# A change to a kernel

A Trainium2 kernel in Tile for eight cores. Each change is traced through the code before it is run; then its result is given, and at the end why.

## The inputs

From the reference program:

~~~python
kernel_name = 'mk_recurrent_d1_jaxref_r8_b58ba0'
_drawn_inputs = setup_float32
def setup_float32(seed: int=0):
    np.random.seed(seed)
    _w = jnp.asarray
    def _L0_attn_setup():
        import jax, jax.numpy as jnp
        import numpy as np
        EMBED_DIM = 256
        NUM_HEADS = 32
        HEAD_DIM = EMBED_DIM // NUM_HEADS
        BATCH = 2
        SEQ_LEN = 256
        key = jax.random.key(0)
        ks = jax.random.split(key, 5)
        scale = 1.0 / np.sqrt(EMBED_DIM)
        x = jax.random.normal(ks[0], (BATCH, SEQ_LEN, EMBED_DIM), dtype=jnp.float32)
        Wq = jax.random.normal(ks[1], (EMBED_DIM, EMBED_DIM), dtype=jnp.float32) * scale
        Wk = jax.random.normal(ks[2], (EMBED_DIM, EMBED_DIM), dtype=jnp.float32) * scale
        Wv = jax.random.normal(ks[3], (EMBED_DIM, EMBED_DIM), dtype=jnp.float32) * scale
        Wo = jax.random.normal(ks[4], (EMBED_DIM, EMBED_DIM), dtype=jnp.float32) * scale
        return {'x': x, 'Wq': Wq, 'Wk': Wk, 'Wv': Wv, 'Wo': Wo}
    _L0_attn_in = _L0_attn_setup()
    def _L0_ffn_setup():
        import jax, jax.numpy as jnp
        import numpy as np
        N_GROUP = 8
        TOPK_GROUP = 3
        TOP_K = 6
        ROUTED_SCALE = 1.0
        key = jax.random.key(0)
        ks = jax.random.split(key, 8)
        B, S, H, I, E = (2, 256, 256, 128, 32)
        SI = 2 * I
        s = 0.02
        return {'hidden_states': jax.random.normal(ks[0], (B, S, H), jnp.float32), 'gate_weight': jax.random.normal(ks[1], (E, H), jnp.float32) * s, 'w1': jax.random.normal(ks[2], (E, I, H), jnp.float32) * s, 'w2': jax.random.normal(ks[3], (E, H, I), jnp.float32) * s, 'w3': jax.random.normal(ks[4], (E, I, H), jnp.float32) * s, 'sw1': jax.random.normal(ks[5], (SI, H), jnp.float32) * s, 'sw2': jax.random.normal(ks[6], (H, SI), jnp.float32) * s, 'sw3': jax.random.normal(ks[7], (SI, H), jnp.float32) * s}
    _L0_ffn_in = _L0_ffn_setup()
    _d = {'L0_attn_x': _L0_attn_in['x'], 'L0_attn_Wq': _L0_attn_in['Wq'], 'L0_attn_Wk': _L0_attn_in['Wk'], 'L0_attn_Wv': _L0_attn_in['Wv'], 'L0_attn_Wo': _L0_attn_in['Wo'], 'L0_ffn_gate_weight': _L0_ffn_in['gate_weight'], 'L0_ffn_w1': _L0_ffn_in['w1'], 'L0_ffn_w2': _L0_ffn_in['w2'], 'L0_ffn_w3': _L0_ffn_in['w3'], 'L0_ffn_sw1': _L0_ffn_in['sw1'], 'L0_ffn_sw2': _L0_ffn_in['sw2'], 'L0_ffn_sw3': _L0_ffn_in['sw3']}
    _x0 = _d['L0_attn_x']
    _d['L0_attn_x'] = jax.random.normal(jax.random.fold_in(jax.random.key(0), 1), (8, 512, 256), dtype=_x0.dtype)
    del _x0
    return _d
def setup_float32(seed=0):
    import zlib
    import numpy as np
    out = dict(_drawn_inputs(seed))
    spreads = {}
    factors = {'L0_attn_Wq': 7.196,
     'L0_attn_Wk': 7.267,
     'L0_attn_Wv': 7.167,
     'L0_attn_Wo': 7.189,
     'L0_ffn_gate_weight': 8.0,
     'L0_ffn_w1': 8.0,
     'L0_ffn_w2': 8.0,
     'L0_ffn_w3': 8.0,
     'L0_ffn_sw1': 7.606,
     'L0_ffn_sw2': 7.551,
     'L0_ffn_sw3': 7.53}
    for name, (base, spread) in spreads.items():
        noise = np.random.default_rng([zlib.crc32(name.encode()), seed]).standard_normal(out[name].shape)
        drawn = base * np.exp(spread * noise) if base else spread * noise
        out[name] = jnp.asarray(drawn.astype(out[name].dtype))
    for name, factor in factors.items():
        out[name] = (out[name] * factor).astype(out[name].dtype)
    return out
def setup_inputs():
    return {k: jnp.asarray(v).astype(jnp.bfloat16) for k, v in setup_float32(0).items()}
~~~

## The kernel

This version passes the check below.

~~~python
import numpy as np
import concourse.bass as bass
import concourse.tile as tile
from concourse import mybir
from concourse.masks import make_identity, make_upper_triangular
BF = mybir.dt.bfloat16
F32 = mybir.dt.float32
F32R = mybir.dt.float32r
ALU = mybir.AluOpType
ACT = mybir.ActivationFunctionType
X = mybir.AxisListType.X
GROUPS = [list(range(8))]
ALL = ("core_a", "core_b", "hbm")
def input_shard_spec():
    return {
        "L0_attn_x": (ALL, None, None),
        "L0_ffn_sw1": (ALL, None),
        "L0_ffn_sw2": (ALL, None),
        "L0_ffn_sw3": (ALL, None),
        "L0_attn_Wv": (ALL, None),
    }
ENG = mybir.EngineType
NTANH = 3
NDIRECT = 3
CAP = 128
def kernel(tc: tile.TileContext, ins: dict, outs: list) -> None:
    nc = tc.nc
    with tc.manual_schedule(engines={ENG.PE, ENG.Activation, ENG.DVE, ENG.Pool, ENG.SP}):
        _body(tc, nc, ins, outs[0])
def _body(tc, nc, ins, out):
    from contextlib import ExitStack
    x_d = ins["L0_attn_x"]
    act = nc.scalar.activation
    ISC = float(1.0 / np.sqrt(8.0))
    V, P_, T = nc.vector, nc.gpsimd, nc.tensor
    with ExitStack() as st:
        sb = st.enter_context(tc.sbuf_pool(name="sb", bufs=1))
        wk = st.enter_context(tc.sbuf_pool(name="wk", bufs=3))
        dr = st.enter_context(tc.tile_pool(name="dr", bufs=1, space=bass.MemoryType.DRAM))
        ps_m = st.enter_context(tc.psum_pool(name="ps_m", bufs=1))
        ps_h = st.enter_context(tc.psum_pool(name="ps_h", bufs=2))
        ps_y = st.enter_context(tc.psum_pool(name="ps_y", bufs=1))
        def S(name, shape, dt=BF):
            return sb.tile(shape, dt, name=name)
        gw = S("gw", [32, 256])
        xb = S("xb", [128, 4, 256])
        w1n = S("w1n", [128, 4, 256])
        w3n = S("w3n", [128, 4, 256])
        w2n = S("w2n", [128, 4, 2, 128])
        wq, wkk, wo = [S(n, [128, 2, 256]) for n in ("wq", "wkk", "wo")]
        sw1, sw3, sw2, wv = [S(n, [32, 256]) for n in ("sw1", "sw3", "sw2", "wv")]
        ones = S("ones", [128, 128])
        ident = S("ident", [128, 128])
        identr = S("identr", [128, 128], F32R)
        zer = S("zer", [128, 256])
        scr = S("scr", [128, 1], F32)
        epst = S("epst", [128, 1], F32)
        wsend = S("wsend", [128, 4, 768])
        wt = S("wt", [128, 4, 8, 768])
        wall = [wt[:, c] for c in range(4)]
        wa0, wb0 = wt[:, 0, :, 0:512], wt[:, 0, :, 512:768]
        ssend = S("ssend", [128, 8, 32])
        sall = S("sall", [128, 8, 8, 32])
        shT = S("shT", [128, 8, 256])
        s_sb = S("s_sb", [128, 4, 256])
        pieces = [(0, 2), (2, 2)]
        osb = [S(f"osb{i}", [128, n, 256]) for i, (j0, n) in enumerate(pieces)]
        oall = [S(f"oall{i}", [128, 8, n, 256]) for i, (j0, n) in enumerate(pieces)]
        pid = nc.sync.partition_id()
        ld = nc.sync.dma_start
        nc.scalar.dma_start(out=xb[:], in_=x_d[0, :, :].rearrange("(p j) e -> p j e", j=4))
        nc.scalar.dma_start(out=gw[:], in_=ins["L0_ffn_gate_weight"][:, :])
        w1v = ins["L0_ffn_w1"].rearrange("(c r) i h -> i r c h", r=8)[:, bass.ds(pid, 1)].rearrange("i r c h -> i (r c) h")
        w3v = ins["L0_ffn_w3"].rearrange("(c r) i h -> i r c h", r=8)[:, bass.ds(pid, 1)].rearrange("i r c h -> i (r c) h")
        w2v = ins["L0_ffn_w2"].rearrange("(c r) (k p) i -> p r c k i", r=8, p=128)[:, bass.ds(pid, 1)].rearrange("p r c k i -> p (r c) k i")
        def ldw(ld, a, b):
            ld(out=w1n[:, a:b], in_=w1v[:, a:b])
            ld(out=w3n[:, a:b], in_=w3v[:, a:b])
            for e in range(a, b):
                ld(out=w2n[:, e], in_=w2v[:, e])
        def ldk(t, key):
            ld(out=t[:], in_=ins[key].rearrange("(k p) f -> p k f", p=128))
        ldw(ld, 0, 1)
        ldw(ld, 1, 2)
        ldw(ld, 2, 3)
        for t, key in ((sw1, "L0_ffn_sw1"), (sw3, "L0_ffn_sw3"), (sw2, "L0_ffn_sw2"), (wv, "L0_attn_Wv")):
            ld(out=t[:], in_=ins[key][:, :])
        ldk(wkk, "L0_attn_Wk")
        ldk(wq, "L0_attn_Wq")
        cc = st.enter_context(tc.collective(
            replica_groups=GROUPS, shared_outs=[w[:] for w in [wt, sall] + oall], sems=16))
        V.memset(zer[:], 0.0)
        V.memset(scr[:], 1.0)
        V.memset(ones[:], 1.0)
        V.memset(epst[:], 1e-5)
        act(out=scr[:], in_=scr[:], func=ACT.Sqrt)
        make_identity(nc, ident[:])
        tri = S("tri", [128, 128])
        make_upper_triangular(nc, tri[:], diag=False)
        iota = S("iota", [128, 256, 2])
        iota1 = S("iota1", [128, 256])
        P_.iota(iota1[:], pattern=[[1, 256]], base=0, channel_multiplier=0, allow_small_or_imprecise_dtypes=True)
        V.tensor_copy(out=iota[:], in_=iota1[:].unsqueeze(2).to_broadcast([128, 256, 2]))
        P_.tensor_copy(out=identr[:], in_=ident[:])
        slot = S("slot", [128, 1], F32)
        P_.iota(slot[:], pattern=[[0, 1]], base=0, channel_multiplier=1, allow_small_or_imprecise_dtypes=True)
        def warm(n, wps):
            for _ in range(n):
                T.matmul(wps[:], zer[:, 0:128], zer[:], start=True, stop=True)
        rr = [0]
        def hp(shape, dt, name):
            rr[0] += 1
            k = rr[0] % 3
            if k == 0:
                return mp(shape, dt, name)
            return ps_h.tile(shape, dt, name=name, tag=("h1", "h3")[k - 1])
        def cp(eng, o, i):
            if eng is nc.scalar:
                eng.copy(out=o, in_=i)
            else:
                eng.tensor_copy(out=o, in_=i)
        def transposes(blocks, dst, eng, name, alloc=None):
            n = len(blocks)
            w = blocks[0].shape[0]
            p = (alloc or hp)([128, n, w], BF, name)
            for q, b in enumerate(blocks):
                T.transpose(p[:, q, :], b, ident[:w, :w])
            cp(eng, dst, p[:])
        mk = [0, 2]
        def mp(shape, dt, name):
            mk[0] += 1
            if mk[1] == 0:
                return ps_m.tile(shape, dt, name=name, tag="m1")
            if mk[1] == 3:
                return ps_m.tile(shape, dt, name=name, tag="m0") if mk[0] % 2 else ya(shape, dt, name)
            return ps_m.tile(shape, dt, name=name, tag=f"m{mk[0] % mk[1]}")
        def ya(shape, dt, name):
            return ps_y.tile(shape, dt, name=name, tag="ya")
        def yb(shape, dt, name):
            return ps_y.tile(shape, dt, name=name, tag="yb")
        pk = [0]
        def pp(shape, dt, name):
            pk[0] += 1
            return (yb if pk[0] % 2 else mp)(shape, dt, name)
        gT = S("gT", [128, 2, 32])
        xrT = S("xrT", [128, 2, 512])
        for k in range(2):
            transposes([xb[:, j, k * 128 : (k + 1) * 128] for j in range(4)],
                       xrT[:, k, :].rearrange("p (j t) -> p j t", j=4), nc.scalar, f"xrp{k}")
            if k == 0:
                transposes([gw[:, q * 128 : (q + 1) * 128] for q in range(2)], gT[:], nc.scalar, "gTp")
        st6 = S("st6", [128, 4, 6], F32)
        mv = S("mv", [128, 4, 2], F32)
        for j in range(4):
            V.bn_stats(out=st6[:, j, :], in_=xb[:, j, :])
        for j in range(4):
            V.bn_aggr(out=mv[:, j, :], in_=st6[:, j, :])
        rstd = S("rstd", [128, 4], F32)
        std = S("std", [128, 4], F32)
        act(out=std[:], in_=mv[:, :, 1], func=ACT.Sqrt, bias=epst[:])
        def wblocks(c):
            b = [w1n[:, c, k * 128 : (k + 1) * 128] for k in range(2)]
            b += [w3n[:, c, k * 128 : (k + 1) * 128] for k in range(2)]
            return b + [w2n[:, c, k, :] for k in range(2)]
        def weights(c, eng, alloc=None, q0=0):
            transposes(wblocks(c)[q0:], wsend[:, c, q0 * 128 :].rearrange("p (q i) -> p q i", i=128), eng, f"wp{c}", alloc)
        winc = [None] * 6
        def wsendout(c):
            d, src = {0: (wa0, wsend[:, 0, 0:512]), 4: (wb0, wsend[:, 0, 512:768]),
                      5: (sall[:].rearrange("p r q i -> p r (q i)"), ssend[:].rearrange("p q i -> p (q i)"))}.get(
                          c) or (wall[c], wsend[:, c, :])
            winc[c] = cc.remote_dma_broadcast_einops(d, src, remote_sem=cc.sems[c], repeat="R p f -> S p R f")
        def wwait(c):
            dst = {0: wa0, 4: wb0, 5: sall[:]}[c] if c in (0, 4, 5) else wall[c]
            cc.wait_inc(cc.sems[c], winc[c], acquire=[dst])
            if c == 5:
                for a, b in ((0, 4), (6, 8)):
                    P_.tensor_copy(out=shT[:, a:b].rearrange("p q (r i) -> p q r i", r=8),
                                   in_=sall[:, :, a:b].rearrange("p r q i -> p q r i"))
        xc = S("xc", [128, 3, 256], F32)
        P_.tensor_tensor(out=xc[:], in0=xb[:, 1:4, :], in1=mv[:, 1:4, 0:1].to_broadcast([128, 3, 256]),
                         op=ALU.subtract)
        b0 = wblocks(0)
        transposes(b0[:4], wsend[:, 0, 0:512].rearrange("p (q i) -> p q i", q=4), nc.vector, "wp0a")
        transposes(b0[4:], wsend[:, 0, 512:768].rearrange("p (q i) -> p q i", q=2), nc.scalar, "wp0b")
        act(out=scr[:], in_=scr[:], func=ACT.Exp)
        wsendout(0)
        wsendout(4)
        lg_ps = hp([128, 4, 32], F32, "lg_ps")
        gs_ps = yb([128, 1, 32], F32, "gs_ps")
        for k in range(2):
            T.matmul(gs_ps[:, 0, :], ones[:], gT[:, k, :], start=(k == 0), stop=(k == 1))
        for j in range(4):
            for k in range(2):
                T.matmul(lg_ps[:, j, :], xrT[:, k, j * 128 : (j + 1) * 128], gT[:, k, :],
                         start=(k == 0), stop=(k == 1))
        w1_ps = ya([128, 6, 128], BF, "w1_ps")
        for q, b in enumerate(wblocks(1)):
            T.transpose(w1_ps[:, q, :], b, ident[:])
        wps2 = yb([128, 256], F32, "wps2")
        warm(6, wps2)
        V.reciprocal(out=rstd[:], in_=std[:])
        mg = S("mg", [128, 4, 32], F32)
        V.tensor_tensor(out=mg[:], in0=gs_ps[:].to_broadcast([128, 4, 32]),
                        in1=mv[:, :, 0:1].to_broadcast([128, 4, 32]), op=ALU.mult)
        xnb = S("xnb", [128, 4, 256])
        def e_xnb(j):
            V.tensor_scalar(out=xnb[:, j, :], in0=xb[:, j, :], scalar1=mv[:, j, 0:1], scalar2=rstd[:, j : j + 1],
                            op0=ALU.subtract, op1=ALU.mult)
        e_xnb(0)
        nmr = S("nmr", [128, 1], F32)
        V.scalar_tensor_tensor(out=nmr[:], in0=mv[:, 1, 0:1], scalar=-1.0, in1=rstd[:, 1:2], op0=ALU.mult, op1=ALU.mult)
        L = S("L", [128, 4, 32], F32)
        V.tensor_tensor(out=L[:], in0=lg_ps[:], in1=mg[:], op=ALU.subtract)
        xnr = S("xnr", [128, 4, 256], F32R)
        xnT = S("xnT", [128, 2, 512])
        P_.tensor_tensor(out=xnr[:, 1:4, :], in0=xc[:], in1=rstd[:, 1:4].unsqueeze(2).to_broadcast([128, 3, 256]),
                         op=ALU.mult)
        wq32 = S("wq32", [128, 2, 256], F32R)
        wk32 = S("wk32", [128, 2, 256], F32R)
        gm = S("gm", [128, 4, 8], F32)
        V.tensor_reduce(out=gm[:].rearrange("p j g -> p (j g)"),
                        in_=L[:].rearrange("p j (g q) -> p (j g) q", q=4), axis=X, op=ALU.max)
        act(out=xnb[:, 1, :], in_=xb[:, 1, :], func=ACT.Identity, bias=nmr[:], scale=rstd[:, 1:2])
        g8 = S("g8", [128, 4, 8], F32)
        for j in range(4):
            V.max(out=g8[:, j, :], in_=gm[:, j, :])
        ex = S("ex", [128, 4, 32], F32)
        msk = S("msk", [128, 4, 8])
        V.tensor_tensor(out=msk[:], in0=gm[:], in1=g8[:, :, 2:3].to_broadcast([128, 4, 8]), op=ALU.is_ge)
        nb = S("nb", [128, 4], F32)
        V.scalar_tensor_tensor(out=nb[:], in0=g8[:, :, 0], scalar=-1.0, in1=rstd[:], op0=ALU.mult, op1=ALU.mult)
        zz = S("zz", [128, 4], F32)
        rank_ps = ps_m.tile([128, 4, 8], F32, name="rank_ps", tag="m1")
        T.matmul(rank_ps[:].rearrange("p j g -> p (j g)"), tri[:], msk[:].rearrange("p j g -> p (j g)"),
                 start=True, stop=False, skip_group_check=True)
        for j in (1, 3):
            T.matmul(rank_ps[:, j, :], ones[:], msk[:, j - 1, :], start=False, stop=True, skip_group_check=True)
        w2_ps = ps_m.tile([128, 6, 128], BF, name="w2_ps", tag="m0")
        for q, b in enumerate(wblocks(2)):
            T.transpose(w2_ps[:, q, :], b, ident[:])
        for j in range(4):
            act(out=ex[:, j, :], in_=L[:, j, :], func=ACT.Exp, bias=nb[:, j : j + 1], scale=rstd[:, j : j + 1],
                accum_out=zz[:, j : j + 1])
        ind = S("ind", [128, 4, 8], F32)
        V.tensor_tensor(out=ind[:], in0=gm[:], in1=g8[:, :, 2:3].to_broadcast([128, 4, 8]), op=ALU.is_lt)
        ml = S("ml", [128, 4, 32], F32)
        V.scalar_tensor_tensor(
            out=ml[:].rearrange("p j (g q) -> p (j g) q", q=4),
            in0=ind[:].rearrange("p j g -> p (j g)").unsqueeze(2).to_broadcast([128, 32, 4]),
            scalar=-1e30, in1=L[:].rearrange("p j (g q) -> p (j g) q", q=4), op0=ALU.mult, op1=ALU.add)
        posb = S("posb", [128, 2, 8, 2])
        for h in range(2):
            V.scalar_tensor_tensor(out=posb[:, h].rearrange("p g j -> p j g"), in0=ind[:, 2 * h : 2 * h + 2, :],
                                   scalar=1000.0, in1=rank_ps[:, 2 * h : 2 * h + 2, :], op0=ALU.mult, op1=ALU.add)
        Gt = S("Gt", [128, 2, 8, 128, 2])
        Sg = S("Sg", [128, 2, 8, 2, 128])
        pos_d = dr.tile([2, 16, 128], BF, name="pos_d")
        posT = S("posT", [32, 128])
        def e_pos():
            ps = ps_m.tile([32, 128], BF, name="pos_ps", tag="m1")
            T.transpose(ps[:], posb[:].rearrange("p h g j -> p (h g j)"), ident[:])
            V.tensor_copy(out=posT[:], in_=ps[:])
            ld(out=pos_d[:].rearrange("h r t -> (h r) t"), in_=posT[:])
        def pos_all(half, g0=0, g1=8, ld=ld):
            ld(out=Sg[:, half, g0:g1].rearrange("p g j t -> p (g j) t"),
               in_=pos_d[half, 2 * g0 : 2 * g1].partition_broadcast(128))
        def e_Sg(half, g0, g1):
            v = Sg[:, half, g0:g1].rearrange("p g j t -> p (g j t)")
            V.tensor_scalar(out=v, in0=v, scalar1=slot[:, 0:1], scalar2=None, op0=ALU.is_equal)
        def onehots(half, g0, g1):
            V.tensor_tensor(out=Gt[:, half, g0:g1],
                            in0=iota[:, 0:128, :].unsqueeze(1).to_broadcast([128, g1 - g0, 128, 2]),
                            in1=posb[:, half, g0:g1, :].unsqueeze(2).to_broadcast([128, g1 - g0, 128, 2]),
                            op=ALU.is_equal)
        onehots(0, 0, 2)
        m8 = S("m8", [128, 4, 8], F32)
        for j in range(4):
            V.max(out=m8[:, j, :], in_=ml[:, j, :])
        e_pos()
        V.tensor_scalar(out=xnr[:, 0, :], in0=xb[:, 0, :], scalar1=mv[:, 0, 0:1], scalar2=rstd[:, 0:1],
                        op0=ALU.subtract, op1=ALU.mult)
        xg = S("xg", [128, 16, 2, 128])
        csl = S("csl", [128, 2, 32])
        cT = S("cT", [32, 2, 128])
        ce_d = dr.tile([2, 32, 128], BF, name="ce_d")
        cebc = S("cebc", [128, 64, 128])
        def gather(ps, half, onehot_of):
            for k in range(2):
                for jj in range(2):
                    T.matmul(ps[:, k, :], xnb[:, half * 2 + jj, k * 128 : (k + 1) * 128], onehot_of(jj),
                             start=(jj == 0), stop=(jj == 1))
        def prep_x(half, gs, eng=None, alloc=None):
            n = len(gs)
            ps = (alloc or pp)([128, n, 2, 128], F32, "xg_ps")
            for i, g in enumerate(gs):
                gather(ps[:, i], half, lambda jj: Gt[:, half, g, :, jj])
            cp(eng or nc.scalar, xg[:, half * 8 + gs[0] : half * 8 + gs[0] + n], ps[:])
        prep_x(0, [0, 1], nc.scalar, hp)
        sel = S("sel", [128, 4, 32], F32)
        ss = S("ss", [128, 4], F32)
        for j in range(4):
            V.scalar_tensor_tensor(out=sel[:, j, :], in0=ml[:, j, :], scalar=m8[:, j, 5:6], in1=ex[:, j, :],
                                   op0=ALU.is_ge, op1=ALU.mult, accum_out=ss[:, j : j + 1])
        den = S("den", [128, 4], F32)
        V.scalar_tensor_tensor(out=den[:], in0=zz[:], scalar=1e-20, in1=ss[:], op0=ALU.mult, op1=ALU.add)
        V.reciprocal(out=den[:], in_=den[:])
        comb = S("comb", [128, 4, 32])
        V.tensor_tensor(out=comb[:], in0=sel[:], in1=den[:].unsqueeze(2).to_broadcast([128, 4, 32]), op=ALU.mult)
        onehots(1, 0, 2)
        P_.tensor_copy(out=xnb[:, 2:4, :], in_=xnr[:, 2:4, :])
        onehots(0, 2, 8)
        G = S("G", [128, 2, 256], F32R)
        def e_ce(half, eng):
            ps = mp([128, 8, 4], F32, "csl_ps")
            for g in range(8):
                for jj in range(2):
                    T.matmul(ps[:, g, :], Gt[:, half, g, :, jj], comb[:, half * 2 + jj, 4 * g : 4 * g + 4],
                             start=(jj == 0), stop=(jj == 1))
            cp(eng, csl[:, half], ps[:].rearrange("p g q -> p (g q)"))
        def e_ceT(half, eng):
            ps = mp([32, 128], BF, "cT_ps")
            T.transpose(ps[:], csl[:, half], ident[:])
            cp(eng, cT[:, half], ps[:])
            ld(out=ce_d[half], in_=cT[:, half])
            if half == 0:
                pos_all(0, 0, 4)
            for lo, hi in ((4, 16), (16, 32)) if half else ((8, 12), (12, 16)):
                ld(out=cebc[:, half * 32 + lo : half * 32 + hi, :], in_=ce_d[half, lo:hi, :].partition_broadcast(128))
        def e_ce2():
            nc.scalar.dma_start(out=cebc[:, 16:32, :], in_=ce_d[0, 16:32, :].partition_broadcast(128))
            pos_all(0, 4, 8, nc.scalar.dma_start)
            ldk(wo, "L0_attn_Wo")
        def e_gate():
            P_.tensor_copy(out=gate[:], in_=smax[:])
            wsendout(5)
            wsendout(2)
        def e_w2():
            cp(nc.scalar, wsend[:, 2, :].rearrange("p (q i) -> p q i", q=6), w2_ps[:])
            mk[0], mk[1] = 0, 2
        cp(nc.scalar, wsend[:, 1, :].rearrange("p (q i) -> p q i", q=6), w1_ps[:])
        wsendout(1)
        P_.tensor_copy(out=wk32[:], in_=wkk[:])
        P_.tensor_copy(out=wq32[:], in_=wq[:])
        def e_xnT():
            ps = mp([128, 2, 4, 128], BF, "xnT_ps")
            for k in range(2):
                for j in range(4):
                    T.transpose(ps[:, k, j, :], xnb[:, j, k * 128 : (k + 1) * 128], ident[:])
            cp(V, xnT[:].rearrange("p k (j t) -> p k j t", j=4), ps[:])
        G_ps = yb([128, 2, 256], F32, "G_ps")
        for eb in range(2):
            for n, j in enumerate((1, 2, 3, 0)):
                T.matmul(G_ps[:, eb, :], xnr[:, j, eb * 128 : (eb + 1) * 128], xnr[:, j, :],
                         start=(n == 0), stop=(n == 3))
        M = S("M", [128, 2, 256], F32R)
        ldw(ld, 3, 4)
        A = S("A", [128, 2, 256])
        smax = S("smax", [128, 2], F32)
        gate = S("gate", [128, 2], F32)
        zrow = S("zrow", [128, 2], F32)
        att = {}
        def e_ssend():
            ps = mp([128, 8, 32], BF, "ssp")
            for q in range(8):
                src = (sw1, sw3, sw2, wv)[q // 2]
                T.transpose(ps[:, q, :], src[:, (q % 2) * 128 : (q % 2 + 1) * 128], ident[:32, :32])
            cp(nc.scalar, ssend[:], ps[:])
        def e_M():
            M_ps = ya([128, 2, 256], F32, "M_ps")
            for eb in range(2):
                for k in range(2):
                    T.matmul(M_ps[:, eb, :], G[:, k, eb * 128 : (eb + 1) * 128], wk32[:, k, :],
                             start=(k == 0), stop=(k == 1))
            cp(nc.scalar, M[:], M_ps[:])
        def e_S():
            S_ps = yb([128, 2, 256], F32, "S_ps")
            for eb in range(2):
                for k in range(2):
                    T.matmul(S_ps[:, eb, :], wq32[:, k, eb * 128 : (eb + 1) * 128], M[:, k, :],
                             start=(k == 0), stop=(k == 1))
            V.tensor_reduce(out=smax[:], in_=S_ps[:], axis=X, op=ALU.max)
            V.tensor_scalar(out=smax[:], in0=smax[:], scalar1=-ISC, scalar2=None, op0=ALU.mult)
            att["S"] = S_ps
        def e_exp():
            S_ps = att["S"]
            for eb in range(2):
                act(out=A[:, eb, :], in_=S_ps[:, eb, :], func=ACT.Exp, bias=smax[:, eb : eb + 1], scale=ISC,
                    accum_out=zrow[:, eb : eb + 1])
        SH = -1
        def units(g):
            if g == SH:
                return [([shT[:, k, q * 128 : (q + 1) * 128] for k in range(2)],
                         [shT[:, 2 + k, q * 128 : (q + 1) * 128] for k in range(2)],
                         sall[:, :, 4 + q, :]) for q in range(2)]
            r = []
            for q in range(4):
                w = wt[:, g // 2, g % 2 * 4 + q, :]
                r.append(([w[:, k * 128 : (k + 1) * 128] for k in range(2)],
                          [w[:, 256 + k * 128 : 256 + (k + 1) * 128] for k in range(2)], w[:, 512:768]))
            return r
        def weigh(ps, g, half, onehot_of):
            for q in range(4):
                for jj in range(2):
                    j = half * 2 + jj
                    T.matmul(ps[:, q, :], comb[:, j, 4 * g + q : 4 * g + q + 1].to_broadcast([128, 128]),
                             onehot_of(jj), start=(jj == 0), stop=(jj == 1))
        def hidden(g, rhs, nk, cbc_of, tanh=False, mid=(), keep=False, pre=()):
            us = units(g)
            nu = len(us)
            h1 = ps_h.tile([128, nu, nk], F32, name="h1", tag="h1")
            h3 = ps_h.tile([128, nu, nk], F32, name="h3", tag="h3")
            for q, (a, b, _) in enumerate(us):
                for k in range(2):
                    T.matmul(h1[:, q, :], a[k], rhs[k], start=(k == 0), stop=(k == 1))
            for q, (a, b, _) in enumerate(us):
                for k in range(2):
                    T.matmul(h3[:, q, :], b[k], rhs[k], start=(k == 0), stop=(k == 1))
            gt = wk.tile([128, nu, nk], BF, name="g", tag="g")
            h = hsb if keep else wk.tile([128, nu, nk], BF, name="h", tag="h")
            if tanh:
                th = wk.tile([128, nu, nk], F32, name="th", tag="th")
                act(out=th[:], in_=h1[:], func=ACT.Tanh, scale=0.5)
                V.scalar_tensor_tensor(out=gt[:], in0=th[:], scalar=1.0, in1=h1[:], op0=ALU.add, op1=ALU.mult)
            else:
                act(out=gt[:], in_=h1[:], func=ACT.Silu)
            for f in pre:
                f()
            cbc = cbc_of()
            for f in mid:
                f()
            if cbc is None:
                V.tensor_tensor(out=h[:], in0=h3[:], in1=gt[:], op=ALU.mult)
                return h, lambda: None
            u = wk.tile([128, nu, nk], BF, name="u", tag="u")
            V.tensor_tensor(out=u[:], in0=h3[:], in1=cbc, op=ALU.mult)
            return h, lambda: V.tensor_tensor(out=h[:], in0=u[:], in1=gt[:], op=ALU.mult)
        ys, yt = [None, None], [None]
        steps = ([(0, 0), (1, 0), (0, 1), (2, 0), (3, 0), (SH, 0), (SH, 1)] + [(g, 0) for g in range(4, 8)]
                 + [(g, 1) for g in range(1, 8)])
        hsb = S("hsb", [128, 2, 256])
        def front(i):
            g, half = steps[i]
            if g == SH:
                return hidden(g, [xnT[:, k, half * 256 : half * 256 + 256] for k in range(2)], 256, lambda: None, keep=half == 1)
            def cbc_of():
                if i < NDIRECT:
                    ps = mp([128, 4, 128], F32, "cb_ps")
                    weigh(ps, g, half, lambda jj: Gt[:, half, g, :, jj])
                    cb = wk.tile([128, 4, 128], BF, name="cb", tag="cb")
                    act(out=cb[:], in_=ps[:], func=ACT.Copy, scale=0.5 if i < NTANH else 1.0)
                    return cb[:]
                r0 = (half * 8 + g) * 4
                return cebc[:, r0 : r0 + 4, :]
            return hidden(g, [xg[:, half * 8 + g, k, :] for k in range(2)], 128, cbc_of, tanh=i < NTANH,
                          mid=mids.get(i, []), pre=pres.get(i, []))
        ygb = [S("ygb0", [128, 256])]
        def reduce(g, h, keep=False):
            yg_ps = mp([128, 256], F32, "yg_ps")
            us = units(g)
            for q in range(4):
                T.matmul(yg_ps[:], h[:, q, :], us[q][2], start=(q == 0), stop=(q == 3))
            yg = ygb[g] if keep else wk.tile([128, 256], BF, name="yg", tag="yg")
            cp(nc.scalar, yg[:], yg_ps[:])
            return yg
        def scatter(half, yg, slots, jjs=(0, 1)):
            first = ys[half] is None
            if first and half:
                mk[1] = 1
                b = ps_m.tile([128, 256], F32, name="yl", tag="m1")
                ys[1] = [yb([128, 256], F32, "y")[:], b[:]]
            elif first:
                y = ya([128, 2, 256], F32, "y")
                ys[0] = [y[:, 0, :], y[:, 1, :]]
                yt[0] = y
            for jj in jjs:
                T.matmul(ys[half][jj], slots(jj), yg, start=first and (half == 1 or jj == 0), stop=False,
                         skip_group_check=True)
        def back(i, h):
            g, half = steps[i]
            if g != SH:
                keep = half == 1 and g < 1
                yg = reduce(g, h, keep)
                if not keep:
                    pend_s.append((i, yg))
                return
            if half == 0:
                shared(half, h)
        def shared(half, h, jjs=(0, 1)):
            us = units(SH)
            for jj in jjs:
                for q in range(2):
                    T.matmul(ys[half][jj], h[:, q, jj * 128 : (jj + 1) * 128], us[q][2], start=False, stop=False,
                             skip_group_check=True)
        def pop_s(jjs=(0, 1), last=True):
            i, yg = pend_s.pop(0) if last else pend_s[0]
            g, half = steps[i]
            do_scatter(g, half, yg, jjs)
        def do_scatter(g, half, yg, jjs=(0, 1)):
            scatter(half, yg[:], lambda jj: Sg[:, half, g, jj, :], jjs)
        I32 = mybir.dt.int32
        ov = S("ov", [128, 8, 2, 2], F32)
        ovm = S("ovm", [128, 9], F32)
        ovb = S("ovb", [128, 9])
        flag = S("flag", [1, 9], I32)
        def e_over():
            for h in range(2):
                V.scalar_tensor_tensor(out=ov[:, :, h].rearrange("p g j -> p j g"), in0=ind[:, 2 * h : 2 * h + 2, :],
                                       scalar=-2000.0, in1=posb[:, h].rearrange("p g j -> p j g"),
                                       op0=ALU.mult, op1=ALU.add)
            V.tensor_reduce(out=ovm[:, 0:8], in_=ov[:].rearrange("p g h j -> p g (h j)"), axis=X, op=ALU.max)
            V.tensor_reduce(out=ovm[:, 8:9], in_=ovm[:, 0:8], axis=X, op=ALU.max)
            V.tensor_scalar(out=ovb[:], in0=ovm[:], scalar1=127.5, scalar2=None, op0=ALU.is_ge)
        def e_flag():
            ps = mp([1, 9], F32, "flag_ps")
            T.matmul(ps[:], ones[:, 0:1], ovb[:], start=True, stop=True)
            V.tensor_copy(out=flag[:], in_=ps[:])
        def e_load():
            att["flag"] = load_flag(flag[0:1, 8:9])
        def load_flag(f):
            return nc.values_load(f, engines=[ENG.PE, ENG.Activation, ENG.DVE, ENG.Pool, ENG.SP], min_val=0, max_val=128)
        G1, x1, s1 = [S(n, [128, 2, 128]) for n in ("G1", "x1", "s1")]
        gt1, u1, hh1 = [S(n, [128, 4, 128]) for n in ("gt1", "u1", "hh1")]
        yg1 = S("yg1", [128, 256])
        pos1 = S("pos1", [128, 2, 2], F32)
        comb1 = S("comb1", [128, 4, 4])
        c1 = S("c1", [128, 4], F32)
        def e_hint():
            tc.mark_branch_hint_location("rest", engines=[ENG.PE, ENG.Activation, ENG.DVE, ENG.Pool, ENG.SP])
        def e_rest():
            h1 = ps_h.tile([128, 4, 128], F32, name="h1", tag="h1")
            h3 = ps_h.tile([128, 4, 128], F32, name="h3", tag="h3")
            pm = mp([128, 4, 128], F32, "rest_ps")
            for t in (h1, h3, pm):
                V.tensor_copy(out=t[:, 0, 0:1], in_=zer[:, 0:1])
            pflat = pm[:, 0:2, :].rearrange("p a f -> p (a f)")
            with tc.If(att["flag"] > 0, label="rest"):
                with tc.For_i(0, 8) as g:
                    here = load_flag(flag[0:1, bass.ds(g, 1)])
                    with tc.If(here > 0):
                        V.tensor_copy(out=wsend[:], in_=wt[:].rearrange("p c (k q) f -> p (c k) q f", q=4)
                                      [:, bass.ds(g, 1)].rearrange("p o q f -> p (o q) f"))
                        V.tensor_copy(out=pos1[:], in_=posb[:, :, bass.ds(g, 1), :].rearrange("p h o j -> p h (o j)"))
                        V.tensor_copy(out=comb1[:], in_=comb[:].rearrange("p j (g q) -> p j g q", q=4)
                                      [:, :, bass.ds(g, 1), :].rearrange("p j o q -> p j (o q)"))
                        for half in range(2):
                            for jj in range(2):
                                V.tensor_scalar(out=G1[:, jj, :], in0=iota[:, 128:256, 0], scalar1=pos1[:, half, jj : jj + 1],
                                                scalar2=None, op0=ALU.is_equal)
                            gather(pm[:, 0:2, :], half, lambda jj: G1[:, jj, :])
                            for jj in range(2):
                                T.matmul(pm[:, 2 + jj, :], G1[:, jj, :], ident[:], start=True, stop=True)
                            cp(nc.scalar, x1[:], pm[:, 0:2, :])
                            cp(nc.scalar, s1[:], pm[:, 2:4, :])
                            for jj in range(2):
                                T.matmul(pm[:, 0, 0:4], G1[:, jj, :], comb1[:, half * 2 + jj, :], start=(jj == 0), stop=(jj == 1))
                            cp(nc.scalar, c1[:], pm[:, 0, 0:4])
                            for k in range(2):
                                T.matmul(h1[:], x1[:, k, :], wsend[:, :, k * 128 : (k + 1) * 128], start=(k == 0), stop=(k == 1))
                            for k in range(2):
                                T.matmul(h3[:], x1[:, k, :], wsend[:, :, 256 + k * 128 : 256 + (k + 1) * 128],
                                         start=(k == 0), stop=(k == 1))
                            act(out=gt1[:], in_=h1[:], func=ACT.Silu)
                            V.tensor_tensor(out=u1[:], in0=h3[:], in1=c1[:].unsqueeze(2).to_broadcast([128, 4, 128]), op=ALU.mult)
                            V.tensor_tensor(out=u1[:], in0=u1[:], in1=gt1[:], op=ALU.mult)
                            for q in range(4):
                                T.matmul(pm[:, q, :], u1[:, q, :], ident[:], start=True, stop=True)
                            cp(nc.scalar, hh1[:], pm[:])
                            for q in range(4):
                                T.matmul(pflat, hh1[:, q, :], wsend[:, q, 512:768], start=(q == 0), stop=(q == 3))
                            cp(nc.scalar, yg1[:], pflat)
                            scatter(half, yg1[:], lambda jj: s1[:, jj, :])
        parts = [[(slice(0, 128), slice(0, 2))],
                 [(slice(32 * q, 32 * q + 32), jj) for jj in range(2) for q in range(4)]]
        osem = [6, 7]
        oinc = [None, None]
        def finish(half):
            j0, nt = pieces[half]
            gl = wk.tile([128, nt, 256], BF, name="gl", tag="gl")
            z = wk.tile([128, nt, 256], BF, name="z", tag="z")
            eng = V if half else P_
            for js in ([slice(0, 1), slice(1, 2)] if half else [slice(0, 2)]):
                act(out=gl[:, js], in_=ys[1][js.start].unsqueeze(1) if half else yt[0][:], func=ACT.Silu)
                xs = slice(j0 + js.start, j0 + js.stop)
                eng.tensor_tensor(out=z[:, js], in0=gl[:, js], in1=s_sb[:, xs, :], op=ALU.mult)
                eng.tensor_tensor(out=osb[half][:, js], in0=z[:, js], in1=xb[:, xs, :], op=ALU.add)
            oinc[half] = []
            for i, (p, jj) in enumerate(parts[half]):
                pat = "R p f -> S p R f" if isinstance(jj, int) else "R p a f -> S p R a f"
                oinc[half].append(cc.remote_dma_broadcast_einops(
                    oall[half][p, :, jj], osb[half][p, jj], remote_sem=cc.sems[osem[half] + i], repeat=pat))
        wos = S("wos", [128, 2, 256])
        P = S("P", [128, 2, 256])
        Rt = S("Rt", [128, 2, 256])
        def e_wos():
            V.reciprocal(out=zrow[:], in_=zrow[:])
            for eb in range(2):
                V.tensor_scalar(out=wos[:, eb, :], in0=wo[:, eb, :], scalar1=zrow[:, eb : eb + 1],
                                scalar2=None, op0=ALU.mult)
        def e_P():
            P_ps = yb([128, 2, 256], F32, "P_ps")
            for fb in range(2):
                for k in range(2):
                    T.matmul(P_ps[:, fb, :], A[:, k, fb * 128 : (fb + 1) * 128], wos[:, k, :],
                             start=(k == 0), stop=(k == 1))
            cp(nc.scalar, P[:], P_ps[:])
        def e_R():
            R_ps = mp([128, 2, 256], F32, "R_ps")
            for eb in range(2):
                for k in range(2):
                    T.matmul(R_ps[:, eb, :], shT[:, 6 + k, eb * 128 : (eb + 1) * 128], P[:, k, :], start=(k == 0), stop=(k == 1))
            cp(nc.scalar, Rt[:], R_ps[:])
        def e_s(jp):
            s_ps = mp([128, 2, 256], F32, "s_ps")
            for jj in range(2):
                for k in range(2):
                    j = jp * 2 + jj
                    T.matmul(s_ps[:, jj, :], xnT[:, k, j * 128 : (j + 1) * 128], Rt[:, k, :],
                             start=(k == 0), stop=(k == 1))
            cp(nc.scalar, s_sb[:, jp * 2 : jp * 2 + 2, :], s_ps[:])
        def send(c, eng, alloc=mp):
            weights(c, eng, alloc)
            wsendout(c)
        wwait(0)
        wwait(4)
        mids = {2: [e_S]}
        pres = {1: [e_w2], 0: [lambda: cp(nc.scalar, G[:], G_ps[:])]}
        hooks = {
            1: [lambda: prep_x(1, [0, 1]), lambda: e_ce(0, nc.scalar), e_M, lambda: e_ceT(0, nc.scalar),
                lambda: prep_x(0, [2, 3], alloc=mp), lambda: wwait(1)],
            2: [e_ssend, e_gate, e_exp, lambda: e_Sg(0, 0, 4), lambda: wwait(5)],
            3: [e_xnT, e_ce2],
            4: [lambda: prep_x(0, [4, 5], alloc=yb), lambda: send(3, nc.scalar)],
            5: [e_wos, lambda: wwait(2), e_over],
            6: [e_P, lambda: e_ce(1, V), e_flag],
            7: [lambda: e_ceT(1, V), lambda: pos_all(1), lambda: prep_x(0, [6, 7]), lambda: wwait(3)],
            8: [e_R, e_load],
            9: [lambda: e_s(0)],
            10: [e_hint, lambda: prep_x(1, [2, 3])],
            11: [lambda: prep_x(1, [4, 5])],
            14: [lambda: prep_x(1, [6, 7], alloc=ya)],
            15: [lambda: e_s(1)],
        }
        late = {
            3: [lambda: onehots(1, 2, 8)],
            6: [lambda: e_Sg(0, 4, 8)],
            11: [lambda: e_Sg(1, 0, 4)],
            13: [lambda: e_Sg(1, 4, 8)],
        }
        mk[1] = 0
        pend_b, pend_s = [], []
        for i in range(len(steps)):
            h, product = front(i)
            if i == 13:
                finish(0)
            if i == 14:
                mk[0], mk[1] = 0, 3
            for f in hooks.get(i, []):
                f()
            product()
            for f in late.get(i, []):
                f()
            if i == 12:
                do_scatter(0, 1, ygb[0])
            while len(pend_s) > (1 if i < 4 else 0):
                pop_s()
            while len(pend_b) > (1 if i >= 16 else 0):
                back(*pend_b.pop(0))
            pend_b.append((i, h))
            if i == 12:
                e_rest()
        back(*pend_b.pop(0))
        pop_s()
        back(*pend_b.pop(0))
        pop_s()
        shared(1, hsb, (0,))
        pop_s((0,), last=False)
        pop_s((1,))
        shared(1, hsb, (1,))
        finish(1)
        ov_ = out.rearrange("r (p j) e -> p r j e", j=4)
        n = 0
        for half, (j0, nt) in enumerate(pieces):
            for i, (p, jj) in enumerate(parts[half]):
                cc.wait_inc(cc.sems[osem[half] + i], oinc[half][i], acquire=[oall[half][p, :, jj]])
                js = j0 + jj if isinstance(jj, int) else slice(j0, j0 + nt)
                (nc.scalar if n % 2 else nc.sync).dma_start(out=ov_[p, :, js], in_=oall[half][p, :, jj])
                n += 1
~~~

## The check

Each version is built for the chip and then run in the instruction-level simulator with its race detector on. The run must end, and the outputs must be finite and agree with the reference within bounds. A version can fail by a data race, a semaphore race, a deadlock, NaN or inf, wrong values, a read of memory that it has not written, or a refusal by the build. The simulator fills memory that was never written with NaN and refuses most reads of bytes that still belong to an earlier tile. Tile gives a tile its slot at its first write; tiles of one tag take their slots in the order in which the code first writes them, while other ready work may be reordered; a deadlock over slots is found when the kernel is built.

## Change 1, to the kernel above

~~~diff
--- before.py
+++ after.py
@@ -2,7 +2,9 @@
 import concourse.bass as bass
 import concourse.tile as tile
 from concourse import mybir
+from concourse.libnrt import PhysicalAddress
 from concourse.masks import make_identity, make_upper_triangular
+from concourse.replica_groups import get_dma_mask_from_physical, logical_to_physical_core_id
 BF = mybir.dt.bfloat16
 F32 = mybir.dt.float32
 F32R = mybir.dt.float32r
@@ -570,10 +572,7 @@
                                 T.matmul(pflat, hh1[:, q, :], wsend[:, q, 512:768], start=(q == 0), stop=(q == 3))
                             cp(nc.scalar, yg1[:], pflat)
                             scatter(half, yg1[:], lambda jj: s1[:, jj, :])
-        parts = [[(slice(0, 128), slice(0, 2))],
-                 [(slice(32 * q, 32 * q + 32), jj) for jj in range(2) for q in range(4)]]
-        osem = [6, 7]
-        oinc = [None, None]
+        oinc = []
         def finish(half):
             j0, nt = pieces[half]
             gl = wk.tile([128, nt, 256], BF, name="gl", tag="gl")
@@ -584,11 +583,27 @@
                 xs = slice(j0 + js.start, j0 + js.stop)
                 eng.tensor_tensor(out=z[:, js], in0=gl[:, js], in1=s_sb[:, xs, :], op=ALU.mult)
                 eng.tensor_tensor(out=osb[half][:, js], in0=z[:, js], in1=xb[:, xs, :], op=ALU.add)
-            oinc[half] = []
-            for i, (p, jj) in enumerate(parts[half]):
-                pat = "R p f -> S p R f" if isinstance(jj, int) else "R p a f -> S p R a f"
-                oinc[half].append(cc.remote_dma_broadcast_einops(
-                    oall[half][p, :, jj], osb[half][p, jj], remote_sem=cc.sems[osem[half] + i], repeat=pat))
+            if half == 0:
+                oinc.append(cc.remote_dma_broadcast_einops(
+                    oall[0][:], osb[0][:], remote_sem=cc.sems[6], repeat="R p a f -> S p R a f"))
+                cc.wait_inc(cc.sems[6], oinc[0], acquire=[oall[0][:]])
+            else:
+                send_last()
+        def route(core, target):
+            p, q = logical_to_physical_core_id(core), logical_to_physical_core_id(target)
+            return get_dma_mask_from_physical(p, q), PhysicalAddress.from_phys(q)
+        def send_last():
+            for arm in tc.SwitchCoreId([ENG.Pool], n=128):
+                rank = arm.logical % 8
+                first = arm.logical - rank
+                mask, to = route(arm.logical, first)
+                for jj in range(2):
+                    cc.remote_dma(oall[1][:, rank, jj], osb[1][:, jj], remote_sem=cc.sems[7 + jj],
+                                  pid=to.pnc, routing_id=arm.pa.rid, dma_engine_mask=mask)
+                if rank == 0:
+                    for jj in range(2):
+                        inc = sum(bin(route(first + r, first)[0]).count("1") for r in range(8))
+                        cc.wait_inc(cc.sems[7 + jj], inc, acquire=[oall[1][:, :, jj]])
         wos = S("wos", [128, 2, 256])
         P = S("P", [128, 2, 256])
         Rt = S("Rt", [128, 2, 256])
@@ -679,10 +694,6 @@
         shared(1, hsb, (1,))
         finish(1)
         ov_ = out.rearrange("r (p j) e -> p r j e", j=4)
-        n = 0
-        for half, (j0, nt) in enumerate(pieces):
-            for i, (p, jj) in enumerate(parts[half]):
-                cc.wait_inc(cc.sems[osem[half] + i], oinc[half][i], acquire=[oall[half][p, :, jj]])
-                js = j0 + jj if isinstance(jj, int) else slice(j0, j0 + nt)
-                (nc.scalar if n % 2 else nc.sync).dma_start(out=ov_[p, :, js], in_=oall[half][p, :, jj])
-                n += 1
+        nc.sync.dma_start(out=ov_[:, :, 0:2], in_=oall[0][:])
+        for jj in range(2):
+            (nc.scalar if jj else nc.sync).dma_start(out=ov_[:, :, 2 + jj], in_=oall[1][:, :, jj])
~~~

### Trace

1. The diff, hunk by hunk.
   - Imports: `PhysicalAddress`, `get_dma_mask_from_physical` and `logical_to_physical_core_id`. No buffer is touched.
   - `parts` and `osem` go, and `oinc` becomes an empty list.
   - Tail of `finish`: half 0 broadcasts all of `osb[0]` into `oall[0]` on `cc.sems[6]` and waits there at once. Half 1 calls `send_last()`.
   - New `route` and `send_last`: a core switch on Pool, two `cc.remote_dma` per arm from `osb[1][:, jj]` to `oall[1][:, rank, jj]` on `cc.sems[7 + jj]`, and waits only under `if rank == 0`.
   - Output loop: nine waits and nine DMAs become three DMAs, one of `oall[0]` and two of `oall[1][:, :, jj]`.

2. Shapes. `osb[0]` is `[128, 2, 256]`, and `"R p a f -> S p R a f"` matches `oall[0]` as `[128, 8, 2, 256]`; the old slices were full, so this is the same transfer. In half 1, `osb[1][:, jj]` is `[128, 256]` and `oall[1][:, rank, jj]` is `[128, 256]`, with rank 0 to 7 and jj 0 or 1, in bounds. The outputs `ov_[:, :, 0:2]`, `[128, 8, 2, 256]`, and `ov_[:, :, 2 + jj]`, `[128, 8, 256]`, match their sources. Columns 0 to 3 of j are each written once.

3. Semaphores in use. The old half 1 used `cc.sems[7]` to `cc.sems[14]`; the new one uses 7 and 8, and 6 stays. The weight exchanges use `cc.sems[0]` to `cc.sems[5]`, through `wsendout(0)`, `(4)`, `(1)`, `(5)`, `(2)` and `(3)`. Sixteen are reserved, so no index is shared or out of range.

4. Does the early wait for half 0 block a core for ever? `finish(0)` runs at i = 13, after `e_rest()` at i = 12. Each core issues its broadcast before its wait, so no core needs another's wait to finish first. The last weight wait, `wwait(3)`, is in `hooks[7]`, already past. Later work in the loop is on T, V and ScalarE; `finish(1)` uses `V`. If Pool holds the wait, only `send_last` comes behind it. There is no cycle.

5. Is the count met on rank 0? For one jj, senders r = 0 to 7 each issue one transfer with the mask from `route(first + r, first)`, and the wait sums the set bits of those same eight masks. Sender 0 sends to itself and is counted. The first, middle and last senders, r = 0, 3, 7, each use `first` = own logical id minus rank = 0 in the first group. The sum follows the masks whatever they are, provided each engine adds one; the Trainium skill's page on DMA bandwidth and descriptors says that each participating engine posts a +1 as its data lands, though for a completion total of 16 the sequencer or full spray may add the rest. The exact rule of `cc.remote_dma` is not printed, so nothing is concluded from it.

6. Could jj = 0 increments meet the wait for jj = 1? They go to `cc.sems[7]` and `cc.sems[8]`, different semaphores. Each has one stage of increments and one full-sum wait, so no partial mixture satisfies it.

7. Is the source complete when it is sent? In `finish(1)` the loop writes `osb[half][:, js]` by V for js 0 and then 1. Both precede `send_last()` in the code, and the sends name `osb[1][:, jj]` as source, a RAW dependency on the tile. The old fine split by 32 partitions disappears with its own waits, all on the same tile. No unordered access shows.

8. Which cores receive `oall[1]`? `mask, to = route(arm.logical, first)` and `pid=to.pnc` direct every sender to the core `first`. Rank 0 sends its slice to core 0, rank 3 sends slice 3 to core 0, and rank 7 sends slice 7 to core 0. The destination expression `oall[1][:, rank, jj]` names an address in the target's SBUF. On core 0 all eight slices of both jj are thus filled, 16 transfers in all.

9. Who writes `oall[1]` on core 3? The old lines broadcast with `repeat="R p f -> S p R f"`, so every core got every slice. Now there is one target only. No `memset`, copy or other DMA in the kernel names `oall[1]`; it appears in `shared_outs`, in the destination of `send_last`, in rank 0's acquire and in the final DMAs. On ranks 1 to 7 no byte of it is written: 8 × 2 × 256 bf16, 8 KiB per partition.

10. Do ranks 1 to 7 read it? The last lines stand outside the switch and outside any rank test: `for jj in range(2): ... dma_start(out=ov_[:, :, 2 + jj], in_=oall[1][:, :, jj])`. Core 3 executes both, sync for jj = 0 and scalar for jj = 1. It has no wait on `cc.sems[7]` or `cc.sems[8]`, and none would be met there. Its source holds memory that no instruction wrote, which the simulator fills with NaN. The only escape would be a check that looks at core 0 alone; the printed text says that outputs must agree and that a version fails by reading unwritten memory, with no such limit.

11. The first half is different: `oall[0]` is still broadcast to all eight cores and acquired on each, so `ov_[:, :, 0:2]` is sound everywhere.

12. Weighing. The one-target send followed by an unconditional read on all ranks is certain on every schedule for seven of eight cores. Nothing found earlier precedes it: the early wait closes and the counts are consistent. The read is met before a comparison of outputs, so an unwritten-memory failure is forecast. The remaining doubt is whether cores other than the first are examined.

Verdict before the run: it reads memory that it has not written, or goes out of bounds (chance of passing: 30 in 100).

### Result

The version read memory that it had not written, or went out of bounds.

~~~text
concourse.bass_interp.WorkerFailure: Worker process crashed during simulation: 2 (exit code 1), 3 (exit code 1), 4 (exit code 1), 5 (exit code 1), 6 (exit code 1), 7 (exit code 1), 8 (exit code 1)
Worker 2 raised RuntimeError: Attempt to read data for sbuf tensor oall1_140 (id: 33) accessed memory that's uninitialized
(The other workers' errors are in this exception's `raised`, and on stderr.)
~~~

## Why change 1 failed

Another version passed the same check. Against the failing version:

~~~diff
--- before.py
+++ after.py
@@ -89,6 +89,7 @@
             ld(out=t[:], in_=ins[key][:, :])
         ldk(wkk, "L0_attn_Wk")
         ldk(wq, "L0_attn_Wq")
+        V.memset(oall[1][:], 0.0)
         cc = st.enter_context(tc.collective(
             replica_groups=GROUPS, shared_outs=[w[:] for w in [wt, sall] + oall], sems=16))
         V.memset(zer[:], 0.0)
~~~

The new `send_last` sends both halves of `osb[1]` to one core only: `mask, to = route(arm.logical, first)` with `pid=to.pnc`, where `first` is the group's rank 0. The removed lines broadcast the second half with `repeat=pat`, where `pat` was `"R p f -> S p R f"`, a push to every core. After the change nothing writes `oall[1]` on ranks 1 to 7.

The closing loop, `dma_start(out=ov_[:, :, 2 + jj], in_=oall[1][:, :, jj])`, stands outside the arms and runs on every core. On ranks 1 to 7 it therefore reads 8 × 2 × 256 bf16, 8 KiB per partition, that no instruction wrote. The message names `oall1_140` as uninitialized, and seven workers crashed, 2 to 8, as many as the cores left out.

The deciding rule is the check's refusal to read unwritten memory, shown by the message; that only rank 0 is a target comes from the code.

The repair is `V.memset(oall[1][:], 0.0)`, placed before `tc.collective`. It gives the bytes a value but delivers no data: ranks 1 to 7 still store zeros as the second half of their own `out`. It silences the check, and that version passed, so those cores' second half was evidently not held to the reference. On a chip, the version without the memset has those cores storing leftover bytes; whether anyone uses their copy is not printed, and this was not run.

The trace in hindsight. The forecast was right. Steps 8 to 10 decided it: one target core, no other writer of `oall[1]`, and an unconditional read on ranks 1 to 7.

Step 4 allowed for "If Pool holds the wait"; `cc.wait_inc` by default executes nothing and holds no engine; the core's later accesses of `oall[0]` wait. Its finding of no cycle stands.

Step 10 is wrong that core 3 "has no wait on `cc.sems[7]` or `cc.sems[8]`, and none would be met there". An access after the join waits for the largest count announced over the arms, and the join pads the other arms up to it. The wait is thus met on ranks 1 to 7 although no data arrives, and the read of unwritten bytes remains.

Step 5 left the increment rule of `cc.remote_dma` open; the passing version uses the same sums, which settles that they are met in the simulator. Step 12's doubt, whether other cores are examined, is settled for reads: seven workers failed. For values, the passing version's zeros indicate that their second half is not compared.

To carry over. When a broadcast is replaced by sends to one core, check every read of the destination that still runs on all cores, and find who writes those bytes on each of them. A memset that makes such a read legal does not deliver the data.
